# A change to a kernel

A Trainium2 kernel in raw Bass for eight cores. Each change is traced through the code before it is run; then its result is given, and at the end why.

## The inputs

From the reference program:

~~~python
kernel_name = 'mk_conv_seq_d2_conv_nchw192_9d1003'
~~~

The reference program's inputs, by name, type and shape, before any split over the cores:

~~~text
x: float32 [4, 192, 128, 128]
L0_conv_g1: float32 [192]
L0_conv_b1: float32 [192]
L0_conv_w_qkv: float32 [576, 192, 1, 1]
L0_conv_w_dw: float32 [576, 1, 3, 3]
L0_conv_temp: float32 [6, 1, 1]
L0_conv_w_head: float32 [6, 6, 3, 3]
L0_conv_w_proj: float32 [192, 192, 1, 1]
L0_conv_g2: float32 [192]
L0_conv_b2: float32 [192]
L0_conv_w_fc1: float32 [384, 192]
L0_conv_b_fc1: float32 [384]
L0_conv_w_fc2: float32 [192, 384]
L0_conv_b_fc2: float32 [192]
L0_conv_w_sa: float32 [1, 192, 3, 3]
L0_conv_b_sa: float32 [1]
L1_conv_ln_w: float32 [192]
L1_conv_ln_b: float32 [192]
L1_conv_in_proj_w: float32 [384, 192]
L1_conv_conv_w: float32 [192, 1, 3, 3]
L1_conv_conv_b: float32 [192]
L1_conv_x_proj_w: float32 [4, 20, 192]
L1_conv_dt_proj_w: float32 [4, 192, 12]
L1_conv_dt_proj_b: float32 [4, 192]
L1_conv_A_log: float32 [4, 192, 4]
L1_conv_Ds: float32 [4, 192]
L1_conv_out_norm_w: float32 [192]
L1_conv_out_norm_b: float32 [192]
L1_conv_out_proj_w: float32 [192, 192]
~~~

## The kernel

This version passes the check below. Parts that the changes do not touch are left out, as marked.

~~~python
import concourse.bass as bass
from concourse import mybir
from contextlib import ExitStack
import numpy as np
FP32 = mybir.dt.float32
BF16 = mybir.dt.bfloat16
FP32R = mybir.dt.float32r
ALU = mybir.AluOpType
ACT = mybir.ActivationFunctionType
AXX = mybir.AxisListType.X
B, C, HH, WW = 1, 192, 128, 128
CORES, IMAGES = 8, 4
L = HH * WW
P = 96
ROWS = 4
NPX = ROWS * WW
CHUNKS = HH // ROWS
HEADS, HD = 6, 32
HID = 384
TAPS = [(dy, dx) for dy in range(3) for dx in range(3)]
PLANE = (HH + 2) * (WW + 2)
LN_EPS = 1e-5
DMA = 16
# ... lines 24 to 29 left out
        self.pairs = b * (CHUNKS // 2) + self.half
# ... lines 31 to 33 left out
        self.is_first = known and self.s == 0
        self.is_real = not known or 0 <= self.s < CHUNKS
        self.is_last = known and self.s == CHUNKS
        self.is_convolved = self.is_real or self.is_last
    def back(self, k):
        return Chunk(self.b, self.j, self.i - k)
# ... lines 40 to 52 left out
def attention_statistics(nc, d):
    with ExitStack() as ctx:
        def sb(name, shape, dt=FP32):
            return ctx.enter_context(nc.sbuf_tensor("a_" + name, shape, dt))
        def ps(name, shape):
            return ctx.enter_context(nc.psum_tensor("a_" + name, shape, FP32))
# ... lines 59 to 61 left out
        def sem(name):
            sems.append(nc.alloc_semaphore("a_" + name))
            return sems[-1]
        PRODS = 6
# ... lines 66 to 68 left out
        ln_gb = sb("ln_gb", [P, 2, 2])
        wqkv = sb("wqkv", [P, 2, 3 * C])
        wdw = sb("wdw", [P, 6, 9])
# ... lines 72 to 77 left out
        consts = sb("consts", [P, 2])
# ... lines 79 to 83 left out
        rstd = sb("rstd", [P, 2, NPX])
        x1 = [sb(f"x1{p}", [P, 2, NPX]) for p in range(2)]
        raw = [sb(f"raw{p}", [P, 4, ROWS + 2, WW + 2]) for p in range(2)]
        v_raw = [sb(f"v_raw{p}", [P, 2, NPX]) for p in range(2)]
        zeros = sb("zeros", [P, WW])
        prod = [sb(f"prod{i}", [P, ROWS + 2, WW]) for i in range(PRODS)]
# ... lines 90 to 109 left out
        stat_ps = ps("stat_ps", [P, NPX])
# ... lines 111 to 136 left out
        ln_done = sem("ln_done")
        r_ready = sem("r_ready")
        xr_done = sem("xr_done")
# ... lines 140 to 146 left out
        conv_seq = sem("conv_seq")
        prod_ready = sem("prod_ready")
        add_seq = sem("add_seq")
# ... lines 150 to 159 left out
        VTAPS, PTAPS, PSUMS = 27, 9, 8
# ... lines 161 to 165 left out
        LATE = 5
# ... lines 167 to 247 left out
            def add(k, t):
                pool.wait_ge(prod_ready, k.c * PTAPS + t + 1)
                if t == 1:
                    if k.c >= 2:
                        pool.wait_ge(qt_ready, k.c * 2 - 2)
                    first = prod[(k.c * PTAPS) % PRODS][:]
                else:
                    pool.wait_ge(add_seq, k.c * PSUMS + t - 1)
                    first = qc[k.p][:]
                nc.gpsimd.tensor_tensor(qc[k.p][:], first, prod[(k.c * PTAPS + t) % PRODS][:], ALU.add).then_inc(add_seq, 1)
# ... lines 258 to 272 left out
        def _(dve):
# ... lines 274 to 278 left out
            def conv(k, tiles, op0, row=0):
                done = k.c * VTAPS + op0
                for t, (dy, dx) in enumerate(TAPS):
                    for h, (src, out) in enumerate(tiles):
                        window = raw[k.p][:, src, dy + row:dy + ROWS, dx:dx + WW]
                        w = wdw[:, src, t:t + 1]
                        if t == 0:
                            ins = nc.vector.tensor_scalar(out, window, w, None, ALU.mult)
                        else:
                            dve.wait_ge(conv_seq, done + len(tiles) * (t - 1) + h + 1)
                            ins = nc.vector.scalar_tensor_tensor(out, window, w, out, ALU.mult, ALU.add)
                        ins.then_inc(conv_seq, 1)
# ... lines 291 to 327 left out
            def step(k):
                now, older = k.back(1), k.back(3)
# ... lines 330 to 411 left out
        def _(act):
            act.wait_ge(w_ready, 2)
            def square(k):
                act.wait_ge(xc_ready, k.q + 1)
                act.wait_ge(sq_summed, k.q)
                nc.scalar.activation(sq[:], xc[k.p][:], ACT.Square).then_inc(sq_ready, 1)
            def deviation(k):
                act.wait_ge(var_ready, k.q + 1)
                act.wait_ge(xr_done, k.q)
                nc.scalar.activation(rstd[:, 0], stat_ps[:], ACT.Ln, bias=consts[:, 0:1]).then_inc(ln_done, 1)
                act.wait_ge(ln_done, k.q + 1)
                nc.scalar.activation(rstd[:, 1], rstd[:, 0], ACT.Exp, scale=-0.5, bias=consts[:, 1:2]).then_inc(r_ready, 1)
# ... lines 424 to 430 left out
            def take_qkv(k, tiles):
# ... lines 432 to 436 left out
                for t in tiles:
# ... lines 438 to 441 left out
                    else:
                        act.wait_ge(v_stored[k.p], k.pairs * DMA)
                        nc.scalar.copy(v_raw[k.p][:, t - 4], qkv_ps[t % 2][:]).then_inc(qkv_evac, 1)
# ... lines 445 to 448 left out
            def take_q(k, i):
                act.wait_ge(gram_done, k.c)
                act.wait_ge(qt_ready, k.c * 2 + i + 1)
                nc.scalar.copy(qkt[:, 2 * i:2 * i + 2, :, 0, :], qt_ps[i][:]).then_inc(qt_evac, 1)
            def take_k(k, i):
                act.wait_ge(kt_ready, k.c * 2 + i + 1)
                nc.scalar.copy(qkt[:, 2 * i:2 * i + 2, :, 1, :], kt_ps[:]).then_inc(kt_evac, 1)
            def product(k, t):
                if t == 0:
                    act.wait_ge(raw_ready, k.c + 1)
                chunk, tap = divmod(k.c * PTAPS + t - PRODS, PTAPS)
                if chunk >= 0:
                    act.wait_ge(add_seq, chunk * PSUMS + max(tap, 1))
                dy, dx = TAPS[t]
                out = prod[(k.c * PTAPS + t) % PRODS]
                nc.scalar.activation(out[:, 0:ROWS], raw[k.p][:, 1, dy:dy + ROWS, dx:dx + WW], ACT.Identity,
                                     scale=wdw[:, 1, t:t + 1], bias=consts[:, 1:2])
                nc.scalar.activation(out[:, ROWS:ROWS + 2], raw[k.p][:, 0, dy + 1:dy + 3, dx:dx + WW], ACT.Identity,
                                     scale=wdw[:, 0, t:t + 1], bias=consts[:, 1:2]).then_inc(prod_ready, 1)
            def square_k(k):
                act.wait_ge(conv_seq, k.c * VTAPS + 18)
                rows = slice(1 if k.is_first else 0, 1 if k.is_last else ROWS)
                for h in range(2):
                    if k.c or h:
                        act.wait_ge(square_seq, k.c * 2 + h)
                    ins = nc.scalar.activation(k_squares[:, rows], kc[k.p][:, h, rows], ACT.Square,
                                               accum_out=k_sums[:, h, k.c:k.c + 1])
                    ins.then_inc(square_seq, 1)
                act.wait_ge(square_seq, k.c * 2 + 2)
                act.sem_inc(k_squared, 1)
            def step(k):
                older = k.back(3)
                def products(lo, hi):
                    for n in range(lo, hi):
                        if older.is_convolved:
                            product(older, n)
# ... lines 485 to 515 left out
            def end(b):
# ... lines 517 to 519 left out
                nc.scalar.activation(nks[:], nk[:], ACT.Sqrt, bias=consts[:, 1:2]).then_inc(fin_s, 1)
# ... lines 521 to 529 left out
        def _(pe):
# ... lines 531 to 540 left out
            def q_transpose(k, i):
                pe.wait_ge(qt_evac, k.c * 2)
                pe.wait_ge(add_seq, (k.c + 1) * PSUMS)
# ... lines 544 to 546 left out
                if i == 1:
                    pe.wait_ge(conv_seq, (k.c + 1) * VTAPS)
                    last = nc.tensor.transpose(qt_ps[i][:, 1, 0], q_low[k.p][:, 0], ident[:])
                last.then_inc(qt_ready, 1)
            def k_transpose(k, i):
                pe.wait_ge(conv_seq, k.c * VTAPS + 18)
# ... lines 553 to 557 left out
            def gram(k):
# ... lines 559 to 561 left out
                for n, r in enumerate(rows):
                    for h in range(2):
                        last = nc.tensor.matmul(gram_ps[:, h, 0:2 * P], qkt[:, r, h, 0], qkt[:, r, h],
                                                start=k.is_first and n == 0, stop=True, skip_group_check=True)
                last.then_inc(gram_done, 1)
            def qkv(k, tiles):
                pe.wait_ge(x1_ready, k.q + 1)
                for t in tiles:
# ... lines 570 to 574 left out
            def mean(k):
                pe.wait_ge(x_summed, k.q + 1)
                pe.wait_ge(r_ready, k.q)
                nc.tensor.matmul(stat_ps[:], mean_w[:], x_sum[:], start=True, stop=True).then_inc(mu_ready, 1)
            def variance(k):
                pe.wait_ge(sq_summed, k.q + 1)
                nc.tensor.matmul(stat_ps[:], mean_w[:], sq_sum[:], start=True, stop=True).then_inc(var_ready, 1)
            def start(b):
                pe.wait_ge(img_done, b)
            def step(k):
# ... lines 585 to 590 left out
                if k.is_real:
                    mean(k)
# ... lines 593 to 600 left out
            def end(b):
# ... lines 602 to 608 left out
                for o in range(2):
                    for n, (h, dx) in enumerate((h, dx) for h in range(2) for dx in range(3)):
                        last = nc.tensor.matmul(conv_ps[:, o], head_conv[:, h, dx, o * P:(o + 1) * P],
                                                s_pad[:, h, dx:dx + HD], start=(n == 0), stop=(n == 5))
# ... lines 613 to 617 left out
            image_loop(pe, step, LATE, start, end)
def attention_and_mlp(nc, d):
    with ExitStack() as ctx:
        def sb(name, shape, dt=FP32):
            return ctx.enter_context(nc.sbuf_tensor("b_" + name, shape, dt))
        def ps(name, shape):
            return ctx.enter_context(nc.psum_tensor("b_" + name, shape, FP32))
        sems = []
        ctx.callback(nc.all_engine_barrier)
        ctx.callback(nc.clear_and_free_semaphores, sems)
# ... lines 628 to 634 stand in the diff
        b1 = sb("b1", [128, 3])
        w1_high, w1_low = sb("w1_high", [P, 2, HID], FP32R), sb("w1_low", [P, 2, HID], FP32R)
        w2_high, w2_low = sb("w2_high", [128, 3, C], FP32R), sb("w2_low", [128, 3, C], FP32R)
        w2 = sb("w2", [128, 3, C])
        b2 = sb("b2", [P, 2])
        wsa = sb("wsa", [P, 2, 9])
        consts = sb("consts", [P, 2])
        zeros = sb("zeros", [9 * PLANE // 1300, 1300])
        mt = sb("mt", [P, 2, C])
# ... lines 644 to 650 stand in the diff
        xg = [sb(f"xg{p}", [P, 2, NPX]) for p in range(2)]
# ... lines 652 to 669 stand in the diff
        mt_loaded = sem("mt_loaded")
        xv_loaded = [sem(f"xv_loaded{p}") for p in range(2)]
        x2_stored = [sem(f"x2_stored{p}") for p in range(2)]
# ... lines 673 to 680 stand in the diff
        x2_ready = sem("x2_ready")
        mu_ready = sem("mu_ready")
        xc_ready = sem("xc_ready")
        sq_ready = sem("sq_ready")
# ... lines 685 to 697 stand in the diff
        y_ready = sem("y_ready")
        y_gelu = sem("y_gelu")
        taps_ready = sem("taps_ready")
        taps_copied = sem("taps_copied")
        loads = [(ln_gb, d["ln2_gb"]), (w1, d["w1"]), (b1, d["b1"]), (w2, d["w2"]), (b2, d["b2"]), (wsa, d["wsa"]), (wdw, d["wdw"])]
        x1v, vv, x2v, yv = (d[k].rearrange("b (h p) n -> b p h n", h=2) for k in ("x1", "v", "x2", "y"))
        planes = d["planes"][:, 0:9 * PLANE].rearrange("b (t r c) -> b t r c", t=9, c=WW + 2)
        TOTAL = B * CHUNKS
        class Turn:
            def __init__(self, j, i, b=0):
                self.j, self.i, self.p, self.b = j, i, i % 2, b
                self.q = 2 * j + i
                self.pairs = j + i // 2
                known = isinstance(j, int)
                self.is_first = known and self.q == 0
# ... lines 713 to 719 stand in the diff
            for j in range(2, CHUNKS // 2):
                step(Turn(j, 0))
                step(Turn(j, 1))
            for b in range(1, B):
# ... lines 724 to 726 left out
            for i in range(LATE):
                step(Turn(0, TOTAL + i))
        block = ctx.enter_context(nc.Block())
        @block.sync
        def _(sp):
            def load(b, s, p, waits=True):
# ... lines 733 to 735 left out
                sp.dma_start(x1[p][:], x1v[b, :, :, px]).then_inc(xv_loaded[p], DMA)
                rows = bass.ds(s * NPX, (ROWS + 2) * WW)
                for h in range(2):
                    sp.dma_start(raw[p][:, h, :, 1:WW + 1],
                                 vv[b, :, h, rows].rearrange("p (r w) -> p r w", w=WW)).then_inc(xv_loaded[p], DMA)
# ... lines 741 to 743 left out
            def store_y(b, s, p):
                sp.wait_ge(y_gelu, (b * CHUNKS + s + 1) * 2)
                sp.dma_start(yv[b, :, :, bass.ds(s * NPX, NPX)], y[p][:]).then_inc(y_stored[p], DMA)
            def store_taps(b, s, p):
                sp.wait_ge(taps_copied, b * CHUNKS + s + 1)
                sp.dma_start(planes[b, :, bass.ds(s * ROWS + 1, ROWS), 1:WW + 1],
                             taps[p][:].rearrange("t (r w) -> t r w", w=WW)).then_inc(taps_stored[p], DMA)
            def place(b, s, first):
                if isinstance(s, int) and s < 0:
                    return None if first else (b - 1, s + CHUNKS)
                if isinstance(s, int) and s >= CHUNKS:
                    return b + 1, s - CHUNKS
                return b, s
            def step(b, s, p, first, last):
# ... lines 758 to 769 stand in the diff
                for s in range(4):
                    step(b, s, s % 2, first, last)
                for j in range(2, CHUNKS // 2 - 1):
                    for p in range(2):
                        step(b, j * 2 + p, p, first, last)
                for s in (CHUNKS - 2, CHUNKS - 1):
                    step(b, s, s % 2, first, last)
# ... lines 777 to 779 left out
                sp.dma_start(dst[:], src).then_inc(w_loaded, DMA)
            load(0, 1, 1, waits=False)
            for b in range(B):
# ... lines 783 to 793 stand in the diff
                sp.wait_ge(taps_stored[p], DMA * B * CHUNKS // 2)
        @block.gpsimd
        def _(pool):
            nc.gpsimd.memset(zeros[:], 0.0)
            nc.gpsimd.memset(mean_w[:], 1.0 / C)
            nc.gpsimd.memset(consts[:, 0:1], LN_EPS)
            for p in range(2):
                nc.gpsimd.memset(raw[p][:, :, :, 0:1], 0.0)
                nc.gpsimd.memset(raw[p][:, :, :, WW + 1:WW + 2], 0.0)
            nc.gpsimd.memset(consts[:, 1:2], 0.0).then_inc(w_ready, 1)
            def sum_squares(k):
                pool.wait_ge(sq_ready, k.q + 1)
                pool.wait_ge(var_ready, k.q)
                nc.gpsimd.tensor_tensor(sq_sum[:], sq[:, 0], sq[:, 1], ALU.add).then_inc(sq_summed, 1)
            def sum_x2(k):
# ... lines 809 to 842 stand in the diff
            nc.vector.tensor_tensor(w1_low[:], w1[:], w1_high[:].bitcast(FP32), ALU.subtract)
            nc.vector.tensor_tensor(w2_low[:], w2[:], w2_high[:].bitcast(FP32), ALU.subtract).then_inc(w_split, 1)
# ... lines 845 to 851 stand in the diff
                dve.wait_ge(xv_loaded[k.p], (k.pairs + 1) * IN_DMAS * DMA)
                dve.wait_ge(o_ready, k.q + 1)
                dve.wait_ge(x2_stored[k.p], k.pairs * DMA)
                if not k.is_first:
                    dve.wait_ge(x2_summed, k.q - 1)
                nc.vector.tensor_tensor(x2[k.p][:], x1[k.p][:], o_ps[:], ALU.add).then_inc(x2_ready, 1)
# ... lines 858 to 939 stand in the diff
                nc.scalar.activation(sq[:], xn[k.p][:], ACT.Square).then_inc(sq_ready, 1)
# ... lines 941 to 1009 stand in the diff
                nc.tensor.matmul(stat_ps[:], mean_w[:], sq_sum[:], start=True, stop=True).then_inc(var_ready, 1)
# ... lines 1011 to 1017 stand in the diff
                        last = nc.tensor.matmul(o_ps[:, o], mt[:, h, P * o:P * o + P], v[k.p][:, h].rearrange("p r w -> p (r w)"),
                                                start=(h == 0), stop=(h == 1))
# ... lines 1020 to 1054 stand in the diff
def gate_and_scan_inputs(nc, d):
    with ExitStack() as ctx:
        def sb(name, shape, dt=FP32):
            return ctx.enter_context(nc.sbuf_tensor("c_" + name, shape, dt))
        def ps(name, shape):
            return ctx.enter_context(nc.psum_tensor("c_" + name, shape, FP32))
# ... lines 1061 to 1063 left out
        def sem(name):
            sems.append(nc.alloc_semaphore("c_" + name))
            return sems[-1]
        mean_w = sb("mean_w", [P, P])
        ones = sb("ones", [P, P])
        ln_gb = sb("ln_gb", [P, 2, 2])
# ... lines 1070 to 1074 left out
        consts = sb("consts", [P, 2])
# ... lines 1076 to 1079 left out
        taps = [sb(f"taps{p}", [P, NPX]) for p in range(2)]
        gate = sb("gate", [P, NPX])
        x4 = [sb(f"x4{p}", [P, 2, NPX]) for p in range(2)]
        xn = [sb(f"xn{p}", [P, 2, NPX]) for p in range(2)]
        xg = [sb(f"xg{p}", [P, 2, NPX]) for p in range(2)]
# ... lines 1085 to 1087 left out
        prod = [sb(f"prod{p}", [P, 2, ROWS, WW]) for p in range(2)]
        rstd = sb("rstd", [P, 2, NPX])
        raw = [sb(f"raw{p}", [P, 2, ROWS + 2, WW + 2]) for p in range(2)]
        zeros = sb("zeros", [P, WW])
        acc = [sb(f"acc{p}", [P, 2, ROWS, WW]) for p in range(2)]
        sz = [sb(f"sz{p}", [P, 2, NPX]) for p in range(2)]
        u = [sb(f"u{p}", [P, 2, ROWS, WW]) for p in range(2)]
        xd = [sb(f"xd{p}", [NDT + NBC, NPX]) for p in range(2)]
        u_back = [sb(f"u_back{p}", [P, ROWS, WW]) for p in range(2)]
        gate_ps = ps("gate_ps", [P, NPX])
        mean_ps = ps("mean_ps", [P, NPX])
        var_ps = ps("var_ps", [P, NPX])
        xz_ps = [ps(f"xz_ps{t}", [P, NPX]) for t in range(4)]
        xd_ps = ps("xd_ps", [P, NPX])
# ... lines 1102 to 1107 left out
        bias_ready = sem("bias_ready")
# ... lines 1109 to 1111 left out
        prod_ready = sem("prod_ready")
# ... lines 1113 to 1122 left out
        ln_done = sem("ln_done")
        r_ready = sem("r_ready")
        xg_ready = sem("xg_ready")
# ... lines 1126 to 1132 left out
        conv_seq = sem("conv_seq")
# ... lines 1134 to 1137 left out
        IN_DMAS, U_DMAS = 5, 4
        VTAPS = 16
        loads = [(ln_gb, d["ln3_gb"]), (w_in, d["w_in"]), (cw, d["cw"]), (cb, d["cb"]), (w_x, d["w_x"]), (b_sa, d["b_sa"])]
        x2v, yv, x4v, zv, uv = (d[k].rearrange("b (h p) n -> b p h n", h=2) for k in ("x2", "y", "x4", "sz", "u"))
        LATE = 5
        block = ctx.enter_context(nc.Block())
        @block.sync
        def _(sp):
# ... lines 1146 to 1166 left out
            def store_u(k):
                lo, hi = 1 if k.is_first else 0, 1 if k.is_last else ROWS
# ... lines 1169 to 1172 left out
                sp.dma_start(uv[b, :, :, px], u[p][:, :, lo:hi, :].rearrange("p h r w -> p h (r w)")).then_inc(u_stored[p], DMA)
                sp.wait_ge(u_turned, k.c + 1)
                last = L - (k.s * NPX + (lo - 1) * WW)
                sp.dma_start(d["u_reversed"][:, last - (hi - lo) * WW:last],
                             u_back[p][LANES - P:P, ROWS - hi:ROWS - lo, :].rearrange("c r w -> c (r w)")).then_inc(u_stored[p], DMA)
# ... lines 1178 to 1203 left out
            for p in range(2):
                sp.wait_ge(x4_stored[p], DMA * B * CHUNKS // 2)
                sp.wait_ge(z_stored[p], DMA * B * CHUNKS // 2)
                sp.wait_ge(u_stored[p], DMA * U_DMAS * B * (CHUNKS // 2 + 1 - p))
        @block.gpsimd
        def _(pool):
# ... lines 1210 to 1220 left out
            def clear(rows):
                z = zeros[:, None, None, :].to_broadcast(rows.shape)
                nc.gpsimd.tensor_tensor(rows, z, z, ALU.add).then_inc(zeros_ready, 1)
            def add_last_tap(k):
                pool.wait_ge(prod_ready, k.c + 1)
                pool.wait_ge(conv_seq, k.c * VTAPS + VTAPS)
                nc.gpsimd.tensor_tensor(acc[k.p][:], acc[k.p][:], prod[k.p][:], ALU.add).then_inc(tail_added, 1)
# ... lines 1228 to 1232 left out
            def sum_squares(k):
                pool.wait_ge(sq_ready, k.q + 1)
                pool.wait_ge(var_ready, k.q)
                nc.gpsimd.tensor_tensor(sq_sum[:], sq[:, 0], sq[:, 1], ALU.add).then_inc(sq_summed, 1)
# ... lines 1237 to 1270 left out
        def _(dve):
# ... lines 1272 to 1279 left out
            def conv(k, lo, hi):
                if lo == 0:
                    dve.wait_ge(raw_ready, k.c + 1)
                    dve.wait_ge(u_ready, k.c - 1) if not k.is_first else dve.wait_ge(u_ready, k.c)
                for i in range(lo, hi):
                    (dy, dx), h, t = TAPS[i // 2], i % 2, i // 2
                    window = raw[k.p][:, h, dy:dy + ROWS, dx:dx + WW]
                    w = cw[:, h, t:t + 1]
                    if t == 0:
                        ins = nc.vector.tensor_scalar(acc[k.p][:, h], window, w, None, ALU.mult)
                    else:
                        dve.wait_ge(conv_seq, k.c * VTAPS + i - 1)
                        ins = nc.vector.scalar_tensor_tensor(acc[k.p][:, h], window, w, acc[k.p][:, h], ALU.mult, ALU.add)
                    ins.then_inc(conv_seq, 1)
# ... lines 1294 to 1311 left out
            def step(k):
                now, older = k.back(1), k.back(3)
# ... lines 1314 to 1325 left out
        def _(act):
# ... lines 1327 to 1329 left out
            def square(k):
                act.wait_ge(xc_ready, k.q + 1)
                act.wait_ge(sq_summed, k.q)
                nc.scalar.activation(sq[:], xn[k.p][:], ACT.Square).then_inc(sq_ready, 1)
# ... lines 1334 to 1337 left out
            def deviation(k):
                nc.scalar.preload_act_table_set("natural_log_exp_and_others")
                act.wait_ge(var_ready, k.q + 1)
                act.wait_ge(xg_ready, k.q)
                nc.scalar.activation(rstd[:, 0], var_ps[:], ACT.Ln, bias=consts[:, 0:1]).then_inc(ln_done, 1)
                act.wait_ge(ln_done, k.q + 1)
                nc.scalar.activation(rstd[:, 1], rstd[:, 0], ACT.Exp, scale=-0.5, bias=consts[:, 1:2]).then_inc(r_ready, 1)
# ... lines 1345 to 1357 left out
            def take_x(k):
                for t in range(2):
                    act.wait_ge(xz_ready, k.q * 4 + t + 1)
                    nc.scalar.activation(raw[k.p][:, t, 2:ROWS + 2, 1:WW + 1],
                                         xz_ps[t][:].rearrange("p (r w) -> p r w", w=WW), ACT.Identity,
                                         bias=bias_in[:, t:t + 1]).then_inc(x_evac, 1)
                act.wait_ge(x_evac, k.q * 2 + 2)
                act.sem_inc(raw_ready, 1)
            def last_tap(k):
                act.wait_ge(raw_ready, k.c + 1)
                act.wait_ge(tail_added, k.c if k.is_first else k.c - 1)
                dy, dx = TAPS[8]
                for h in range(2):
                    last = nc.scalar.activation(prod[k.p][:, h], raw[k.p][:, h, dy:dy + ROWS, dx:dx + WW], ACT.Identity,
                                                scale=cw[:, h, 8:9], bias=consts[:, 1:2])
# ... lines 1373 to 1438 left out
            def mean(k):
                pe.wait_ge(x4_summed, k.q + 1)
                pe.wait_ge(xc_ready, k.q)
                nc.tensor.matmul(mean_ps[:], mean_w[:], x4_sum[:], start=True, stop=True).then_inc(mu_ready, 1)
# ... lines 1443 to 1471 left out
ORDER_ROWS = 2 * 2 * STATES
def split_and_turn(nc, d):
    with ExitStack() as ctx:
        def sb(name, shape, dt=FP32):
            return ctx.enter_context(nc.sbuf_tensor("t_" + name, shape, dt))
# ... lines 1477 to 1479 left out
        def sem(name):
            sems.append(nc.alloc_semaphore("t_" + name))
            return sems[-1]
# ... lines 1483 to 1570 left out
UNIT = 512
# ... lines 1572 to 1575 left out
LANES = 128
# ... lines 1577 to 1586 left out
        self.both, self.columns, self.direction, self.reverse, _ = passes[o]
        order = passes[o][-1]
        self.first = k == order[0]
# ... lines 1590 to 1622 left out
    tiles = [[(True, False, 0, False, forward), (True, True, 1, False, forward)],
             [(False, False, 2, True, backward), (False, True, 1, False, forward),
              (False, True, 3, True, backward), (False, False, 0, False, range(OUT_UNITS))]]
# ... lines 1626 to 1630 left out
        x.gives, x.begun, x.added, x.products = gives, begun, added, products
# ... lines 1632 to 1642 left out
def selective_scans(nc, d):
    with ExitStack() as ctx:
        def sb(name, shape, dt=FP32):
            return ctx.enter_context(nc.sbuf_tensor("d_" + name, shape, dt))
        def ps(name, shape):
            return ctx.enter_context(nc.psum_tensor("d_" + name, shape, FP32))
# ... lines 1649 to 1651 left out
        def sem(name):
            sems.append(nc.alloc_semaphore("d_" + name))
            return sems[-1]
        ROW_RANK = 3 * 2 * STATES
        DT_PARTS, BC_PARTS = 4, 2
# ... lines 1657 to 1686 left out
        y_ps = ps("y_ps", [LANES, UNIT])
# ... lines 1688 to 2121 left out
def output_projection(nc, d, stored):
    with ExitStack() as ctx:
        def sb(name, shape, dt=FP32):
            return ctx.enter_context(nc.sbuf_tensor("e_" + name, shape, dt))
        def ps(name, shape):
            return ctx.enter_context(nc.psum_tensor("e_" + name, shape, FP32))
# ... lines 2128 to 2130 left out
        def sem(name):
            sems.append(nc.alloc_semaphore("e_" + name))
            return sems[-1]
        mean_w = sb("mean_w", [P, P])
        ln_gb = sb("ln_gb", [P, 2, 2])
        w_out = sb("w_out", [P, 2, C])
        consts = sb("consts", [P, 2])
# ... lines 2138 to 2147 left out
        rstd = sb("rstd", [P, 2, NPX])
        stat_ps = [ps(f"stat_ps{i}", [P, NPX]) for i in range(2)]
# ... lines 2150 to 2160 left out
        ln_done = sem("ln_done")
        r_ready = sem("r_ready")
        yr_done = sem("yr_done")
        yz_ready = sem("yz_ready")
        o_ready = sem("o_ready")
        out_ready = sem("out_ready")
        CHUNKS = HH // ROWS // 2
        TOTAL = B * CHUNKS
# ... lines 2169 to 2178 left out
            def back(self, k):
                return Chunk(self.j, self.i - k)
# ... lines 2181 to 2290 left out
            def deviation(k):
                act.wait_ge(var_ready, k.q + 1)
                act.wait_ge(yr_done, k.q)
                nc.scalar.activation(rstd[:, 0], stat_ps[1][:], ACT.Ln, bias=consts[:, 0:1]).then_inc(ln_done, 1)
                act.wait_ge(ln_done, k.q + 1)
                nc.scalar.activation(rstd[:, 1], rstd[:, 0], ACT.Exp, scale=-0.5, bias=consts[:, 1:2]).then_inc(r_ready, 1)
            def square(k):
                act.wait_ge(yc_ready, k.q + 1)
                act.wait_ge(sq_summed, k.q)
                nc.scalar.activation(sq[:], yn[k.p][:], ACT.Square).then_inc(sq_ready, 1)
# ... lines 2301 to 2320 left out
            def mean(k):
                pe.wait_ge(y_summed, k.q + 1)
                pe.wait_ge(yc_ready, k.q)
                nc.tensor.matmul(stat_ps[0][:], mean_w[:], y_sum[:], start=True, stop=True).then_inc(mu_ready, 1)
# ... lines 2325 to 2338 left out
def layout(inputs):
    a = {k: np.asarray(v) for k, v in inputs.items()}
    C, P = 192, 96
# ... lines 2342 to 2453 left out
~~~

## The check

Each version is built for the chip and then run in the instruction-level simulator with its race detector on. The run must end, and the outputs must be finite and agree with the reference within bounds. A version can fail by a data race, a semaphore race, a deadlock, NaN or inf, wrong values, a read of memory that it has not written, or a refusal by the build. The simulator fills memory that was never written with NaN and refuses most reads of bytes that still belong to an earlier tile.

## Change 1, to the kernel above

~~~diff
--- before.py
+++ after.py
@@ -628,7 +628,7 @@
         def sem(name):
             sems.append(nc.alloc_semaphore("b_" + name))
             return sems[-1]
-        PRODS, VTAPS, PTAPS, PSUMS, IN_DMAS = 6, 9, 9, 8, 3
+        VTAPS, IN_DMAS = 18, 3
         mean_w = sb("mean_w", [P, P])
         ln_gb = sb("ln_gb", [P, 2, 2])
         w1 = sb("w1", [P, 2, HID])
@@ -644,7 +644,6 @@
         x1 = [sb(f"x1{p}", [P, 2, NPX]) for p in range(2)]
         wdw = sb("wdw", [P, 6, 9])
         raw = [sb(f"raw{p}", [P, 2, ROWS + 2, WW + 2]) for p in range(2)]
-        prod = [sb(f"prod{i}", [P, ROWS, WW]) for i in range(PRODS)]
         v = [sb(f"v{p}", [P, 2, ROWS, WW]) for p in range(2)]
         x2 = [sb(f"x2{p}", [P, 2, NPX]) for p in range(2)]
         xn = [sb(f"xn{p}", [P, 2, NPX]) for p in range(2)]
@@ -652,18 +651,21 @@
         x2_sum = sb("x2_sum", [P, NPX])
         sq = sb("sq", [P, 2, NPX])
         sq_sum = sb("sq_sum", [P, NPX])
-        rstd = sb("rstd", [P, 2, NPX])
+        log_var = sb("log_var", [P, NPX])
         xg_high = [sb(f"xg_high{p}", [P, 2, NPX], FP32R) for p in range(2)]
         xg_low = [sb(f"xg_low{p}", [P, 2, NPX], FP32R) for p in range(2)]
-        hid = sb("hid", [128, 3, NPX])
-        hid_high, hid_low = sb("hid_high", [128, 3, NPX], FP32R), sb("hid_low", [128, 3, NPX], FP32R)
+        hid = [sb(f"hid{p}", [128, 3, NPX]) for p in range(2)]
+        hid_high = [sb(f"hid_high{p}", [128, 3, NPX], FP32R) for p in range(2)]
+        hid_low = [sb(f"hid_low{p}", [128, 3, NPX], FP32R) for p in range(2)]
         y = [sb(f"y{p}", [P, 2, NPX]) for p in range(2)]
         taps = [sb(f"taps{p}", [9, NPX]) for p in range(2)]
         o_ps = ps("o_ps", [P, 2, NPX])
         stat_ps = ps("stat_ps", [P, NPX])
-        h_ps = [ps(f"h_ps{p}", [128, NPX]) for p in range(2)]
-        y_ps = [ps(f"y_ps{p}", [P, NPX]) for p in range(2)]
-        taps_ps = ps("taps_ps", [9, NPX])
+        acc_ps = [ps(f"acc_ps{h}", [P, ROWS, WW]) for h in range(2)]
+        mlp_ps = [ps(f"mlp_ps{i}", [128, NPX]) for i in range(3)]
+        y_ps = mlp_ps[0][0:P, :]
+        h_ps = [mlp_ps[1], mlp_ps[2], mlp_ps[1]]
+        taps_ps = mlp_ps[2][0:9, :]
         w_loaded = sem("w_loaded")
         w_ready = sem("w_ready")
         border_zero = sem("border_zero")
@@ -673,8 +675,8 @@
         y_stored = [sem(f"y_stored{p}") for p in range(2)]
         taps_stored = [sem(f"taps_stored{p}") for p in range(2)]
         conv_seq = sem("conv_seq")
-        prod_ready = sem("prod_ready")
-        add_seq = sem("add_seq")
+        bias_ready = sem("bias_ready")
+        w1_folded = sem("w1_folded")
         x2_summed = sem("x2_summed")
         sq_summed = sem("sq_summed")
         o_ready = sem("o_ready")
@@ -685,13 +687,11 @@
         var_ready = sem("var_ready")
         ln_done = sem("ln_done")
         r_ready = sem("r_ready")
-        xr_done = sem("xr_done")
         w_high = sem("w_high")
         w_split = sem("w_split")
         xg_done = sem("xg_done")
         xg_high_ready = sem("xg_high_ready")
         xg_ready = sem("xg_ready")
-        h_high = sem("h_high")
         h_split = sem("h_split")
         h_ready = sem("h_ready")
         h_gelu = sem("h_gelu")
@@ -713,7 +713,7 @@
                 self.is_real = not known or 0 <= self.q < TOTAL
             def back(self, k):
                 return Turn(self.j, self.i - k, self.b)
-        LATE = 3
+        LATE = 4
         def turns(eng, step):
             for i in range(4):
                 step(Turn(0, i))
@@ -758,12 +758,12 @@
                 store_x2(b, s, p)
                 if not (last and isinstance(s, int) and s + 2 >= CHUNKS):
                     load(*place(b, s + 2, first), p)
+                at = place(b, s - 4, first)
+                if at:
+                    store_taps(*at, p)
                 at = place(b, s - 3, first)
                 if at:
-                    store_taps(*at, 1 - p)
-                at = place(b, s - 2, first)
-                if at:
-                    store_y(*at, p)
+                    store_y(*at, 1 - p)
             def image(b, first=False, last=False):
                 sp.wait_ge(o_ready, b * CHUNKS)
                 sp.dma_start(mt[:], d["mt"][b]).then_inc(mt_loaded, DMA)
@@ -783,11 +783,10 @@
                 sp.dma_start(d["planes"][b, 0:9 * PLANE].rearrange("(p n) -> p n", n=1300), zeros[:]).then_inc(border_zero, DMA)
             sp.wait_ge(border_zero, DMA * B)
             image(0, first=True, last=True)
-            store_taps(B - 1, CHUNKS - 3, 1)
-            store_y(B - 1, CHUNKS - 2, 0)
-            store_taps(B - 1, CHUNKS - 2, 0)
-            store_y(B - 1, CHUNKS - 1, 1)
-            store_taps(B - 1, CHUNKS - 1, 1)
+            for s in range(CHUNKS, CHUNKS + LATE):
+                store_taps(B - 1, s - 4, s % 2)
+                if s - 3 < CHUNKS:
+                    store_y(B - 1, s - 3, (s - 3) % 2)
             for p in range(2):
                 sp.wait_ge(x2_stored[p], DMA * B * CHUNKS // 2)
                 sp.wait_ge(y_stored[p], DMA * B * CHUNKS // 2)
@@ -809,34 +808,41 @@
                 pool.wait_ge(x2_ready, k.q + 1)
                 pool.wait_ge(mu_ready, k.q)
                 nc.gpsimd.tensor_tensor(x2_sum[:], x2[k.p][:, 0], x2[k.p][:, 1], ALU.add).then_inc(x2_summed, 1)
-            def add(k, t):
-                pool.wait_ge(prod_ready, k.q * PTAPS + t + 1)
-                if t == 1:
-                    if k.q >= 2:
-                        pool.wait_ge(o_ready, k.q - 1)
-                    first = prod[(k.q * PTAPS) % PRODS][:]
-                else:
-                    pool.wait_ge(add_seq, k.q * PSUMS + t - 1)
-                    first = v[k.p][:, 1]
-                nc.gpsimd.tensor_tensor(v[k.p][:, 1], first, prod[(k.q * PTAPS + t) % PRODS][:], ALU.add).then_inc(add_seq, 1)
-            def adds(k, lo, hi):
-                if k.is_real:
-                    for t in range(lo, hi):
-                        add(k, t)
+            def split_xg_low(k):
+                pool.wait_ge(xg_high_ready, k.q + 1)
+                if k.q >= 2:
+                    pool.wait_ge(h_ready, k.q * 3 - 3)
+                nc.gpsimd.tensor_tensor(xg_low[k.p][:], xg[k.p][:], xg_high[k.p][:].bitcast(FP32),
+                                        ALU.subtract).then_inc(xg_ready, 1)
+            def split_hid_low(k, t):
+                pool.wait_ge(h_gelu, k.q * 3 + t + 1)
+                if k.q >= 2:
+                    pool.wait_ge(y_ready, k.q * 2 - 2)
+                nc.gpsimd.tensor_tensor(hid_low[k.p][:, t], hid[k.p][:, t], hid_high[k.p][:, t].bitcast(FP32),
+                                        ALU.subtract).then_inc(h_split, 1)
             def step(k):
-                if k.is_first:
-                    adds(k, 1, 9)
                 if k.back(1).is_real:
                     sum_squares(k.back(1))
-                adds(k.back(-1), 1, 3)
+                if k.back(2).is_real:
+                    split_hid_low(k.back(2), 0)
                 if k.is_real:
                     sum_x2(k)
-                adds(k.back(-1), 3, 9)
+                for t in (1, 2):
+                    if k.back(2).is_real:
+                        split_hid_low(k.back(2), t)
+                if k.back(1).is_real:
+                    split_xg_low(k.back(1))
             turns(pool, step)
         @block.vector
         def _(dve):
             dve.wait_ge(w_loaded, DMA * len(loads))
             dve.wait_ge(w_ready, 1)
+            dve.wait_ge(bias_ready, 1)
+            nc.vector.tensor_tensor(b1[:], b1[:], mlp_ps[0][:, 0:3], ALU.add)
+            for h in range(2):
+                last = nc.vector.tensor_scalar(w1[:, h], w1[:, h], ln_gb[:, h, 0:1], None, ALU.mult)
+            last.then_inc(w1_folded, 1)
+            dve.wait_ge(w1_folded, 1)
             nc.vector.tensor_copy(w1_high[:], w1[:])
             nc.vector.tensor_copy(w2_high[:], w2[:]).then_inc(w_high, 1)
             dve.wait_ge(w_high, 1)
@@ -845,7 +851,7 @@
             def center(k):
                 dve.wait_ge(mu_ready, k.q + 1)
                 dve.wait_ge(x2_ready, k.q + 1)
-                dve.wait_ge(xg_ready, k.q)
+                dve.wait_ge(xg_done, k.q)
                 mu = stat_ps[:].unsqueeze(1).broadcast_to([P, 2, NPX])
                 nc.vector.tensor_tensor(xn[k.p][:], x2[k.p][:], mu, ALU.subtract).then_inc(xc_ready, 1)
             def add_x1(k):
@@ -858,82 +864,59 @@
             def normalize(k):
                 dve.wait_ge(r_ready, k.q + 1)
                 dve.wait_ge(xc_ready, k.q + 1)
-                r = rstd[:, 1:2, :].broadcast_to([P, 2, NPX])
-                nc.vector.tensor_tensor(xn[k.p][:], xn[k.p][:], r, ALU.mult).then_inc(xr_done, 1)
-                dve.wait_ge(xr_done, k.q + 1)
-                for h in range(2):
-                    last = nc.vector.tensor_scalar(xg[k.p][:, h], xn[k.p][:, h], ln_gb[:, h, 0:1], ln_gb[:, h, 1:2],
-                                                   ALU.mult, ALU.add)
-                last.then_inc(xg_done, 1)
-            def split_xg_high(k):
-                dve.wait_ge(xg_done, k.q + 1)
-                if not k.is_first:
-                    dve.wait_ge(h_ready, k.q * 3 - 3)
-                nc.vector.tensor_copy(xg_high[k.p][:], xg[k.p][:]).then_inc(xg_high_ready, 1)
-            def split_xg_low(k):
-                dve.wait_ge(xg_high_ready, k.q + 1)
-                nc.vector.tensor_tensor(xg_low[k.p][:], xg[k.p][:], xg_high[k.p][:].bitcast(FP32),
-                                        ALU.subtract).then_inc(xg_ready, 1)
-            def split_hid(k, t):
-                if not k.is_real:
-                    return
-                dve.wait_ge(h_gelu, k.q * 3 + t + 1)
-                dve.wait_ge(y_ready, k.q * 2)
-                nc.vector.tensor_copy(hid_high[:, t], hid[:, t]).then_inc(h_high, 1)
-                dve.wait_ge(h_high, k.q * 3 + t + 1)
-                nc.vector.tensor_tensor(hid_low[:, t], hid[:, t], hid_high[:, t].bitcast(FP32),
-                                        ALU.subtract).then_inc(h_split, 1)
+                if k.q >= 2:
+                    dve.wait_ge(xg_ready, k.q - 1)
+                r = stat_ps[:].unsqueeze(1).broadcast_to([P, 2, NPX])
+                nc.vector.tensor_tensor(xg[k.p][:], xn[k.p][:], r, ALU.mult).then_inc(xg_done, 1)
             def conv(k, lo, hi):
                 if not k.is_real:
                     return
                 for t in range(lo, hi):
                     dy, dx = TAPS[t]
-                    window = raw[k.p][:, 0, dy:dy + ROWS, dx:dx + WW]
-                    w = wdw[:, 4, t:t + 1]
-                    if t == 0:
-                        dve.wait_ge(xv_loaded[k.p], (k.pairs + 1) * IN_DMAS * DMA)
-                        if k.q >= 2:
-                            dve.wait_ge(o_ready, k.q - 1)
-                        ins = nc.vector.tensor_scalar(v[k.p][:, 0], window, w, None, ALU.mult)
-                    else:
-                        dve.wait_ge(conv_seq, k.q * VTAPS + t)
-                        ins = nc.vector.scalar_tensor_tensor(v[k.p][:, 0], window, w, v[k.p][:, 0], ALU.mult, ALU.add)
-                    ins.then_inc(conv_seq, 1)
+                    for h in range(2):
+                        window = raw[k.p][:, h, dy:dy + ROWS, dx:dx + WW]
+                        w = wdw[:, 4 + h, t:t + 1]
+                        if k.q or t:
+                            dve.wait_ge(conv_seq, k.q * VTAPS + 2 * (t - 1) + h + 1)
+                        if t == 0:
+                            dve.wait_ge(xv_loaded[k.p], (k.pairs + 1) * IN_DMAS * DMA)
+                            ins = nc.vector.tensor_scalar(acc_ps[h][:], window, w, None, ALU.mult)
+                        else:
+                            if t == 8 and k.q >= 2:
+                                dve.wait_ge(o_ready, k.q - 1)
+                            ins = nc.vector.scalar_tensor_tensor(v[k.p][:, h] if t == 8 else acc_ps[h][:], window, w,
+                                                                 acc_ps[h][:], ALU.mult, ALU.add)
+                        ins.then_inc(conv_seq, 1)
             def copy_taps(k):
                 dve.wait_ge(taps_ready, k.q + 1)
                 dve.wait_ge(taps_stored[k.p], k.pairs * DMA)
-                nc.vector.tensor_copy(taps[k.p][:], taps_ps[:]).then_inc(taps_copied, 1)
+                nc.vector.tensor_copy(taps[k.p][:], taps_ps).then_inc(taps_copied, 1)
             def step(k):
                 if k.is_first:
                     conv(k, 0, 9)
-                conv(k.back(-1), 0, 1)
-                split_hid(k.back(2), 0)
                 if k.back(1).is_real:
                     center(k.back(1))
-                split_hid(k.back(2), 1)
-                conv(k.back(-1), 1, 2)
-                split_hid(k.back(2), 2)
-                conv(k.back(-1), 2, 4)
+                conv(k.back(-1), 0, 3)
                 if k.is_real:
                     add_x1(k)
+                conv(k.back(-1), 3, 5)
                 if k.back(1).is_real:
                     normalize(k.back(1))
-                if k.back(1).is_real:
-                    split_xg_high(k.back(1))
-                if k.back(1).is_real:
-                    split_xg_low(k.back(1))
-                conv(k.back(-1), 4, 9)
-                if k.back(3).is_real:
-                    copy_taps(k.back(3))
+                conv(k.back(-1), 5, 9)
+                if k.back(4).is_real:
+                    copy_taps(k.back(4))
             turns(dve, step)
         @block.scalar
         def _(act):
             act.wait_ge(w_ready, 1)
             act.wait_ge(w_loaded, DMA * len(loads))
+            act.wait_ge(w1_folded, 1)
             def gelu_h(k, t):
-                act.wait_ge(h_split, k.q * 3)
+                if k.q >= 2:
+                    act.wait_ge(y_ready, k.q * 2 - 2)
                 act.wait_ge(h_ready, k.q * 3 + t + 1)
-                nc.scalar.activation(hid[:, t], h_ps[t % 2][:], ACT.Gelu, bias=b1[:, t:t + 1]).then_inc(h_gelu, 1)
+                nc.scalar.activation(hid_high[k.p][:, t], h_ps[t][:], ACT.Gelu, bias=b1[:, t:t + 1])
+                nc.scalar.activation(hid[k.p][:, t], h_ps[t][:], ACT.Gelu, bias=b1[:, t:t + 1]).then_inc(h_gelu, 1)
             def square(k):
                 act.wait_ge(xc_ready, k.q + 1)
                 act.wait_ge(sq_summed, k.q)
@@ -941,69 +924,65 @@
             def deviation(k):
                 nc.scalar.preload_act_table_set("natural_log_exp_and_others")
                 act.wait_ge(var_ready, k.q + 1)
-                act.wait_ge(xr_done, k.q)
-                nc.scalar.activation(rstd[:, 0], stat_ps[:], ACT.Ln, bias=consts[:, 0:1]).then_inc(ln_done, 1)
+                nc.scalar.activation(log_var[:], stat_ps[:], ACT.Ln, bias=consts[:, 0:1]).then_inc(ln_done, 1)
                 act.wait_ge(ln_done, k.q + 1)
-                nc.scalar.activation(rstd[:, 1], rstd[:, 0], ACT.Exp, scale=-0.5, bias=consts[:, 1:2]).then_inc(r_ready, 1)
+                nc.scalar.activation(stat_ps[:], log_var[:], ACT.Exp, scale=-0.5, bias=consts[:, 1:2]).then_inc(r_ready, 1)
+            def split_xg_high(k):
+                act.wait_ge(xg_done, k.q + 1)
+                if k.q >= 2:
+                    act.wait_ge(h_ready, k.q * 3 - 3)
+                nc.scalar.copy(xg_high[k.p][:], xg[k.p][:]).then_inc(xg_high_ready, 1)
             def gelu_y(k, h):
                 act.wait_ge(y_stored[k.p], k.pairs * DMA)
                 if not k.is_first:
                     act.wait_ge(taps_ready, k.q - 1)
                 act.wait_ge(y_ready, k.q * 2 + h + 1)
-                nc.scalar.activation(y[k.p][:, h], y_ps[h][:], ACT.Gelu, bias=b2[:, h:h + 1]).then_inc(y_gelu, 1)
-            def products(k, lo, hi):
-                if not k.is_real:
-                    return
-                for t in range(lo, hi):
-                    if t == 0:
-                        act.wait_ge(xv_loaded[k.p], (k.pairs + 1) * IN_DMAS * DMA)
-                    chunk, tap = divmod(k.q * PTAPS + t - PRODS, PTAPS)
-                    if chunk >= 0:
-                        act.wait_ge(add_seq, chunk * PSUMS + max(tap, 1))
-                    dy, dx = TAPS[t]
-                    nc.scalar.activation(prod[(k.q * PTAPS + t) % PRODS][:], raw[k.p][:, 1, dy:dy + ROWS, dx:dx + WW],
-                                         ACT.Identity, scale=wdw[:, 5, t:t + 1], bias=consts[:, 1:2]).then_inc(prod_ready, 1)
+                nc.scalar.activation(y[k.p][:, h], y_ps, ACT.Gelu, bias=b2[:, h:h + 1]).then_inc(y_gelu, 1)
             def step(k):
-                old, following = k.back(2), k.back(-1)
-                if k.is_first:
-                    products(k, 0, 9)
-                for t in range(3):
-                    if old.is_real:
-                        gelu_h(old, t)
-                    if t:
-                        products(following, t - 1, t)
-                if k.back(1).is_real:
-                    square(k.back(1))
-                products(following, 2, 3)
-                if k.back(1).is_real:
-                    deviation(k.back(1))
-                if k.back(1).is_real or old.is_real:
+                late, old, now = k.back(3), k.back(2), k.back(1)
+                if now.is_real:
+                    square(now)
+                if late.is_real:
+                    gelu_y(late, 0)
+                if old.is_real:
+                    gelu_h(old, 0)
+                if now.is_real:
+                    deviation(now)
                     nc.scalar.preload_act_table_set("gelu_and_others")
-                products(following, 3, 6)
                 if old.is_real:
-                    gelu_y(old, 0)
-                products(following, 6, 7)
+                    gelu_h(old, 1)
+                if late.is_real:
+                    gelu_y(late, 1)
                 if old.is_real:
-                    gelu_y(old, 1)
-                products(following, 7, 9)
+                    gelu_h(old, 2)
+                if now.is_real:
+                    split_xg_high(now)
+            nc.scalar.preload_act_table_set("gelu_and_others")
             turns(act, step)
         @block.tensor
         def _(pe):
             pe.wait_ge(w_ready, 1)
             pe.wait_ge(w_loaded, DMA * len(loads))
-            def fc1(k, tiles):
-                pe.wait_ge(w_split, 1)
+            for t in range(3):
+                for h in range(2):
+                    last = nc.tensor.matmul(mlp_ps[0][:, t:t + 1], w1[:, h, 128 * t:128 * t + 128], ln_gb[:, h, 1:2],
+                                            start=(h == 0), stop=(h == 1))
+            last.then_inc(bias_ready, 1)
+            pe.wait_ge(w_split, 1)
+            def fc1(k, t):
                 pe.wait_ge(xg_ready, k.q + 1)
-                for t in tiles:
-                    pe.wait_ge(h_gelu, k.q * 3 + t - 1 if t >= 2 else k.q * 3)
-                    for h in range(2):
-                        for n, (w, x) in enumerate(((w1_high, xg_high), (w1_high, xg_low), (w1_low, xg_high))):
-                            last = nc.tensor.matmul(h_ps[t % 2][:], w[:, h, 128 * t:128 * t + 128], x[k.p][:, h],
-                                                    start=(h == 0 and n == 0), stop=(h == 1 and n == 2))
-                    last.then_inc(h_ready, 1)
+                if t == 1:
+                    pe.wait_ge(taps_copied, k.q - 2) if k.q >= 3 else None
+                else:
+                    pe.wait_ge(h_gelu, k.q * 3 + (1 if t == 2 else 0))
+                for h in range(2):
+                    for n, (w, x) in enumerate(((w1_high, xg_high), (w1_high, xg_low), (w1_low, xg_high))):
+                        last = nc.tensor.matmul(h_ps[t][:], w[:, h, 128 * t:128 * t + 128], x[k.p][:, h],
+                                                start=(h == 0 and n == 0), stop=(h == 1 and n == 2))
+                last.then_inc(h_ready, 1)
             def mean(k):
                 pe.wait_ge(x2_summed, k.q + 1)
-                pe.wait_ge(r_ready, k.q)
+                pe.wait_ge(xg_done, k.q)
                 nc.tensor.matmul(stat_ps[:], mean_w[:], x2_sum[:], start=True, stop=True).then_inc(mu_ready, 1)
             def variance(k):
                 pe.wait_ge(sq_summed, k.q + 1)
@@ -1011,7 +990,6 @@
             def attend(k):
                 pe.wait_ge(mt_loaded, (k.b + 1) * DMA)
                 pe.wait_ge(conv_seq, (k.q + 1) * VTAPS)
-                pe.wait_ge(add_seq, (k.q + 1) * PSUMS)
                 pe.wait_ge(x2_ready, k.q)
                 for o in range(2):
                     for h in range(2):
@@ -1020,35 +998,38 @@
                 last.then_inc(o_ready, 1)
             def fc2(k, h):
                 pe.wait_ge(h_split, k.q * 3 + 3)
-                pe.wait_ge(y_gelu, k.q * 2)
+                pe.wait_ge(y_gelu, k.q * 2 + h)
                 for t in range(3):
                     for n, (w, x) in enumerate(((w2_high, hid_high), (w2_high, hid_low), (w2_low, hid_high))):
-                        last = nc.tensor.matmul(y_ps[h][:], w[:, t, P * h:P * h + P], x[:, t],
+                        last = nc.tensor.matmul(y_ps, w[:, t, P * h:P * h + P], x[k.p][:, t],
                                                 start=(t == 0 and n == 0), stop=(t == 2 and n == 2))
                 last.then_inc(y_ready, 1)
             def gate_taps(k):
-                pe.wait_ge(taps_copied, k.q)
+                pe.wait_ge(h_gelu, min(k.q + 2, TOTAL - 1) * 3 + 2)
                 for h in range(2):
                     pe.wait_ge(y_gelu, k.q * 2 + h + 1)
-                    last = nc.tensor.matmul(taps_ps[:], wsa[:, h], y[k.p][:, h], start=(h == 0), stop=(h == 1))
+                    last = nc.tensor.matmul(taps_ps, wsa[:, h], y[k.p][:, h], start=(h == 0), stop=(h == 1))
                 last.then_inc(taps_ready, 1)
             def step(k):
-                old = k.back(2)
-                if old.is_real:
-                    fc1(old, range(0, 2))
-                if k.back(1).is_real:
-                    mean(k.back(1))
-                if old.is_real:
-                    fc1(old, range(2, 3))
+                late, old = k.back(3), k.back(2)
                 if k.is_real:
                     attend(k)
+                if late.is_real:
+                    fc2(late, 0)
+                if old.is_real:
+                    fc1(old, 0)
                 if k.back(1).is_real:
                     variance(k.back(1))
-                if k.back(3).is_real:
-                    gate_taps(k.back(3))
                 if old.is_real:
-                    fc2(old, 0)
-                    fc2(old, 1)
+                    fc1(old, 1)
+                if late.is_real:
+                    fc2(late, 1)
+                if old.is_real:
+                    fc1(old, 2)
+                if k.back(4).is_real:
+                    gate_taps(k.back(4))
+                if k.is_real:
+                    mean(k)
             turns(pe, step)
 DIRS, RANK, STATES = 4, 12, 4
 NDT, NBC = DIRS * RANK, DIRS * 2 * STATES
~~~

### Trace

1. Hunks in order.
   - Constants: `PRODS`, `PTAPS`, `PSUMS` go and `VTAPS` becomes 18.
   - SBUF: `prod` goes, `rstd` becomes `log_var`, and `hid`, `hid_high`, `hid_low` are doubled.
   - PSUM: `acc_ps` (2) and `mlp_ps` (3) are added. `y_ps` is `mlp_ps[0]`, `h_ps` is banks 1, 2, 1 of that list, and `taps_ps` is in `mlp_ps[2]`.
   - Semaphores: `bias_ready` and `w1_folded` are new; `prod_ready`, `add_seq`, `xr_done`, `h_high` are removed.
   - `LATE` 3 to 4, with the SP stores of taps and y one turn later.
   - Pool: the adds go, the low splits arrive.
   - DVE: weight folding, convolution of both halves in PSUM, a shorter normalize, `copy_taps(k.back(4))`.
   - ACT: two Gelus per hidden tile, Exp into `stat_ps`, `split_xg_high`.
   - PE: bias matmuls, new waits in `fc1`, `mean`, `fc2`, `gate_taps`, and a new order.

2. Space. PSUM: `o_ps` 2 banks, `stat_ps` 1, `acc_ps` 2, `mlp_ps` 3, in total 8 of 8. SBUF: prod frees 12288 bytes, rstd 2048, and the hidden tiles add 18432, so growth is 4096. The printed tiles come to roughly 152 KB, far below 208 KiB. Space holds.

3. Start-up. PE writes `mlp_ps[0][:, t:t + 1]` for three columns, each with its own start. The Trainium skill on PSUM says that `first_mm` clears bits and not data, and each column's pair is finished before the next starts, so earlier columns stay. DVE waits `bias_ready`, adds to `b1`, scales `w1`, and increments `w1_folded`. ACT waits that before it uses `b1`. PE reads the unscaled `w1` before `bias_ready`, so the scaling cannot overtake it. `fc2` writes bank `mlp_ps[0]` only after `w_split`, behind the DVE read. Every byte has a writer.

4. Does `stat_ps` carry four roles safely? `mean(k)` waits `xg_done` k, so `normalize(k-1)` has read the bank. `center(k)` precedes `square(k)` and hence `variance(k)`. Ln is waited by `ln_done` k+1 before Exp writes. `normalize(k)` waits `r_ready` k+1. Each DVE operation has one PSUM input. Closed.

5. Convolution. With k.q=1, t=0, h=0 the wait is `conv_seq` 18-2+1=17, which covers turn 0's t=8, h=0 read of `acc_ps[0]`; h=1 waits 18. At t=1, h=0 it waits 19. The write of `v` at t=8 waits `o_ready` q-1, that is `attend(q-2)`. `attend` waits 18(q+1). Only DVE touches these two banks. Closed.

6. Hidden path. `gelu_h(q,t)` waits `y_ready` 2q-2, so `fc2(q-2,1)` has read `hid_high` and, through `h_split`, Pool has read `hid`. `fc1(q,0)` waits `h_gelu` 3q, covering tile 2 of q-1 in `mlp_ps[1]`; `fc1(q,2)` waits 3q+1, covering tile 0. `split_xg_high` and `split_xg_low` wait `h_ready` 3q-3. `normalize` waits `xg_ready` q-1 before it overwrites `xg`. `fc2(q,1)` waits `y_gelu` 2q+1, so the shared `y_ps` is read first. Closed.

7. Is there a cycle? In turn k, PE runs attend(k), fc2(k-3,0), fc1(k-2,0), variance(k-1), fc1(k-2,1), fc2(k-3,1), fc1(k-2,2), gate_taps(k-4), mean(k). `fc2(k-3,1)` needs `gelu_y(k-3,0)`, whose taps wait is k-4, met by gate_taps(k-5) a turn earlier. `variance(k-1)` needs center, square and sum, whose inputs are from turn k-1. `gelu_h(k-2,1)` follows deviation, whose variance is earlier on PE. `sum_x2(k)` follows only `split_hid_low(k-2,0)`. No cycle appears. Lines 733-735 of `load` are not printed and settle nothing here.

8. The `mlp_ps[2]` bank in mid-run. The old `pe.wait_ge(taps_copied, k.q)` in `gate_taps` is gone. At turn 10, `fc1(8,1)` waits `taps_copied` 6, so `copy_taps(5)` is done; `gate_taps(6)` then waits `h_gelu` 8*3+2=26, so tile 1 of 8 is read. The only `taps_copied` protection of one gate write from the previous copy is therefore the intervening `fc1(q,1)`. For q below 3 no earlier gate exists. Mid-run is closed.

9. What protects the tail, where `fc1` stops? TOTAL is 32, and the turns run to 35.
   - Turn 33: `fc1(31,1)` waits `taps_copied` 29, covering `copy_taps(28)`; then `gate_taps(29)` writes.
   - Turn 34: `old` is 32, not real, so no `fc1`. `gate_taps(30)` waits `h_gelu` 31*3+2=95 and `y_gelu` 61 and 62.
   - Turn 35: `gate_taps(31)` waits `h_gelu` 95 and `y_gelu` 63 and 64.

   Neither waits for `copy_taps(29)` or `copy_taps(30)` directly.

10. Is there an indirect order? `gelu_y(31,·)` waits `taps_ready` 30, which says `gate_taps(29)` has written, not that it was copied. It also waits `y_stored[1]` of 15*16, met by the store of y 29. SP issues that at s=32 after `store_taps(28)`, which waits `taps_copied` 29, so only `copy_taps(28)`. `y_ready` 64 is from `fc2(31,1)`, ahead of `gate_taps(30)` on PE. The last DVE results that PE or ACT waits for, `xg_done` 32, `conv_seq` and `taps_copied` 29, precede `copy_taps(29)`. No chain closes it.

11. In time: `gelu_y(31,1)` needs only `fc2(31,1)`, so it runs beside `gate_taps(30)`. Once both are done, `gate_taps(31)` writes partitions 0-8 of `mlp_ps[2]` while DVE, released by `taps_ready` 31, reads the same bytes in `copy_taps(30)`. The Trainium skill on PSUM calls a TensorE write beside a VectorE read of one bank and quadrant a collision. The two accesses start from almost the same event.

12. Other tail checks: SP's s=32..35 store taps 28..31 and y 29..31, matching the counts waited at the end. `y[p]` is rewritten only after `taps_ready` q-1, so `gate_taps(q-2)` has read it.

13. Weighing: start-up, space, statistics, convolution and hidden tiles hold. The unordered pair is the tail write of `taps_ps` by `gate_taps(30)` and `gate_taps(31)` against the copies of 29 and 30. It exists on every schedule as a missing order, and wrong taps would be only its consequence. The forecast is a data race in PSUM.

Verdict before the run: it fails with a data race (chance of passing: 7 in 100).

### Result

The version failed with a data race.

~~~text
PsumBankConflict: PSUM bank conflict (core 0): PE WRITE(b_mlp_ps2) and the earlier DVE READ(b_mlp_ps2) both use PSUM bank 7, partitions 0-31, and nothing orders them: the earlier instruction is DVE instruction #1804 and engine PE is only synchronized with DVE instructions through #1803.
Prior Instruction I-11073 : DVE TensorCopy wait:S[b_taps_stored1]>=224 out=[dt.float32@b_taps1_set:[[512, 9], [1, 512]]] in=[dt.float32@b_mlp_ps2_set:[[512, 9], [1, 512]]]  update:S[b_taps_copied]++1
Current Instruction I-14116 :  PE Matmult wait:S[b_y_gelu]>=61 out=[dt.float32@b_mlp_ps2_set:[[512, 9], [1, 512]]] in=[dt.float32@b_y0_set:[[1024, 96], [1, 512]], dt.float32@b_wsa_set:[[18, 96], [1, 9]]] start_tensor_calc=True stop_tensor_calc=False tile_size=(128, 32) tile_position=(0, 0) 
~~~

## Trying a fix

Steps 9 and 10 found this fault. `taps_stored1` at 224 marks `copy_taps(29)`, DVE instruction #1804; `y_gelu` at 61 marks `gate_taps(30)`, the PE write to `b_mlp_ps2`. The removed `taps_copied` wait is the line at fault and must return beside the new `h_gelu` wait.

~~~diff
--- before.py
+++ after.py
@@ -1006,4 +1006,5 @@
                 last.then_inc(y_ready, 1)
             def gate_taps(k):
+                pe.wait_ge(taps_copied, k.q)
                 pe.wait_ge(h_gelu, min(k.q + 2, TOTAL - 1) * 3 + 2)
                 for h in range(2):
~~~

`gate_taps(30)` now waits for 30 copies and `gate_taps(31)` for 31, which closes both tail pairs. While `fc1` runs, its tile 1 has already waited for the same count, so nothing tightens there. In the tail, `copy_taps(29)` needs `gate_taps(29)` and the earlier tap stores, none of which needs `gate_taps(30)`, so no cycle appears. No space is added. The remaining risk is a second fault hidden by the first, or one in a left-out line. Chance of passing: 90 in 100.

The patched version passed the check.

The run confirms that the restored wait closes the reported fault and that no deadlock or second fault shows up in the check; the patched version was not run on a chip. The patch cures the fault, for `gate_taps(31)` as well. It adds no order while `fc1` runs and gives up only the tail overlap of a gate write with the previous copy. Of the change, only the removal of this one wait is taken back.

## Why change 1 failed

Before the change `gate_taps` carried its own `pe.wait_ge(taps_copied, k.q)`, in every turn. Afterwards the wait in `fc1(k, 1)` stood in for it, and the last of these is in `fc1(31, 1)`, in turn 33, while `gate_taps` still runs in turns 34 and 35. The Trainium skill on PSUM gives the rule: a TensorE write beside a VectorE read of one bank and quadrant raises `PSUM_COLLISION`, with wrong read data. Whether the accesses meet on a chip was not run.

The trace in hindsight. The forecast was right. Step 9 decided it, and step 10 closed the indirect routes. The message names the `gate_taps(30)` pair; the `gate_taps(31)` pair of step 11 is equally unordered in the code, but the message does not show it.

Step 7 is false in one phrase: "`sum_x2(k)` follows only `split_hid_low(k-2,0)`". In the same Pool turn `sum_squares(k-1)` comes before it as well. That one needs `sq_ready` k and `var_ready` k-1, both from work that does not depend on `sum_x2(k)`, so no cycle arises.

Step 11 is false where it says that `gelu_y(31,1)` "needs only `fc2(31,1)`". It also waits for `y_stored[1]` at 15*16 and `taps_ready` 30, as step 10 has it. Neither count needs `gate_taps(30)` or `copy_taps(29)`, so the conclusion stands.

The patched version settles for the check the doubts on start-up, `stat_ps`, convolution, hidden tiles and deadlock. Step 7 left the unprinted lines of `load` open.

To carry over. When a buffer's reuse is protected by a wait inside another stage of a software pipeline, run the drain turns by hand: once that stage stops being real, check that the next write is still ordered, directly or through other waits, after the last read.
